# A change to a kernel

A Trainium2 kernel in raw Bass for eight cores. Each change is traced through the code before it is run; then its result is given, and at the end why.

## The inputs

From the reference program:

~~~python
kernel_name = 'mk_macaron_d1_jaxref_1024_02a5f0'
def setup_inputs(seed: int = 0):
    np.random.seed(seed)
    _w = jnp.asarray
    def _L0_attn_setup():
        import jax, jax.numpy as jnp
        import numpy as np
        D_MODEL = 1024
        N_HEADS = 16
        HEAD_DIM = D_MODEL // N_HEADS
        key = jax.random.key(seed)
        ks = jax.random.split(key, 9)
        B, T = (2, 2048)
        s = 1.0 / np.sqrt(D_MODEL)
        x = jax.random.normal(ks[0], (B, T, D_MODEL), dtype=jnp.float32)
        Wq = jax.random.uniform(ks[1], (D_MODEL, D_MODEL), jnp.float32, -s, s)
        bq = jax.random.uniform(ks[2], (D_MODEL,), jnp.float32, -s, s)
        Wk = jax.random.uniform(ks[3], (D_MODEL, D_MODEL), jnp.float32, -s, s)
        bk = jax.random.uniform(ks[4], (D_MODEL,), jnp.float32, -s, s)
        Wv = jax.random.uniform(ks[5], (D_MODEL, D_MODEL), jnp.float32, -s, s)
        bv = jax.random.uniform(ks[6], (D_MODEL,), jnp.float32, -s, s)
        Wp = jax.random.uniform(ks[7], (D_MODEL, D_MODEL), jnp.float32, -s, s)
        bp = jax.random.uniform(ks[8], (D_MODEL,), jnp.float32, -s, s)
        return {'x': x, 'Wq': Wq, 'bq': bq, 'Wk': Wk, 'bk': bk, 'Wv': Wv, 'bv': bv, 'Wp': Wp, 'bp': bp}
    _L0_attn_in = _L0_attn_setup()
    def _L0_ffn_setup():
        import jax, jax.numpy as jnp
        import numpy as np
        E = 8
        K = 2
        D = 1024
        B, N = (4, 4096)
        DC = 512
        key = jax.random.key(seed)
        ks = jax.random.split(key, 6)
        x = jax.random.normal(ks[0], (B, N, D), jnp.float32)
        cond = jax.random.normal(ks[1], (B, N, DC), jnp.float32)
        mask = jnp.ones((B, N), jnp.float32)
        W_shared = jax.random.normal(ks[2], (D, D), jnp.float32) * 0.02
        W_expert = jax.random.normal(ks[3], (D, D), jnp.float32) * 0.02
        W_gate = jax.random.normal(ks[4], (D, E - 1), jnp.float32) * 0.02
        bias = jnp.zeros((D,), jnp.float32)
        return dict(x=x, cond=cond, mask=mask, W_shared=W_shared, W_expert=W_expert, W_gate=W_gate, bias=bias)
    _L0_ffn_in = _L0_ffn_setup()
    _d = {
        "L0_attn_x": _L0_attn_in["x"],
        "L0_attn_Wq": _L0_attn_in["Wq"],
        "L0_attn_bq": _L0_attn_in["bq"],
        "L0_attn_Wk": _L0_attn_in["Wk"],
        "L0_attn_bk": _L0_attn_in["bk"],
        "L0_attn_Wv": _L0_attn_in["Wv"],
        "L0_attn_bv": _L0_attn_in["bv"],
        "L0_attn_Wp": _L0_attn_in["Wp"],
        "L0_attn_bp": _L0_attn_in["bp"],
        "L0_ffn_cond": _L0_ffn_in["cond"],
        "L0_ffn_mask": _L0_ffn_in["mask"],
        "L0_ffn_W_shared": _L0_ffn_in["W_shared"],
        "L0_ffn_W_expert": _L0_ffn_in["W_expert"],
        "L0_ffn_W_gate": _L0_ffn_in["W_gate"],
        "L0_ffn_bias": _L0_ffn_in["bias"],
    }
    _x0 = _d["L0_attn_x"]
    _d["L0_attn_x"] = jax.random.normal(jax.random.fold_in(jax.random.key(seed), 1), (16, 2048, 1024), dtype=_x0.dtype)
    del _x0
    return _d
~~~

## The kernel

This version passes the check below. Parts that the changes do not touch are left out, as marked.

~~~python
import contextlib
import numpy as np
import concourse.bass as bass
import concourse.mybir as mybir
from concourse.bass_utils import run_bass_kernel_spmd
F32 = mybir.dt.float32
BF16 = mybir.dt.bfloat16
AF = mybir.ActivationFunctionType
ALU = mybir.AluOpType
AX = mybir.AxisListType
D = 1024
SEQ = 2048
NSEQ = 2
NCHUNK = 8
NTILE = 32
DCN = 8
HPN = 8
EPS = 1e-5
SCALE = 0.125
BOUND = -0.55 * SCALE
NXA = 6
NXC = 8
NXN = 4
NQK = 4
NST = 6
QUADS_HP = 20
NQUAD = NSEQ * HPN * QUADS_HP
def quad(k):
    hpg, r = divmod(k, QUADS_HP)
    s, hp = divmod(hpg, HPN)
    c = 0
    while r >= 2 * (c + 1):
        r -= 2 * (c + 1)
        c += 1
    return s, hp, c, 2 * r, hpg * 4 + c
def is_first(k):
    return quad(k)[3] == 0
def is_end(k):
    s, hp, c, j, u = quad(k)
    return j == 4 * c + 2
def is_diag(k):
    s, hp, c, j, u = quad(k)
    return j >= 4 * c
def k_off(c, j):
    return max(0, j - 4 * c) * 128
def ffn_order(l, i):
    out = []
    for t in range(4):
        for h in range(2):
            out.append(("f", l, 4 * i + t, h))
        if t:
            out.append(("sx", l, 4 * i + t - 1))
    out.append(("sx", l, 4 * i + 3))
    return out
def qkv_order(i):
    return ([("q", i, hp) for hp in range(HPN)] + [("k", i, hp) for hp in range(HPN)]
            + [("v", 4 * i + t, h) for t in range(4) for h in range(2)])
def a_order():
    parts = [[], []]
    o = parts[0]
# ... lines 61 to 84 left out
    for i in range(1, 9):
        if i == 5:
            o = parts[1]
        x = qkv_order(i - 1)
        aux = {k: [] for k in range(24)}
        if i < 8:
            aux[1].append(("r", 1, i))
            for t in range(4):
                aux[2 + t].append(("a", 1, 4 * i + t))
                aux[6 + t].append(("t", 1, 4 * i + t))
        if i < 7:
            for t in range(4):
                aux[4 + t].append(("ld", 4 * i + 4 + t))
                aux[8 + t].append(("st", 4 * i + 4 + t))
                aux[13 + t].append(("a", 0, 4 * i + 4 + t))
                aux[16 + t].append(("t", 0, 4 * i + 4 + t))
            aux[12].append(("r", 0, i + 1))
            aux[20].append(("ga", 0, i + 1))
            aux[22].append(("gb", 0, i + 1))
        for k, e in enumerate(x):
# ... lines 105 to 109 left out
            if k == 9:
                o.append(("n", 0, i - 1))
            if k == 17:
                o.append(("n", 1, i - 1))
        if i in (4, 8):
            o += [("b1", i // 4 - 1), ("b2", i // 4 - 1)]
        if i < 7:
            o += ffn_order(0, i + 1)
    return parts
def c_order():
    parts = [[], []]
    for i in range(9):
        o = parts[0] if i < 4 else parts[1]
        if i < 8:
            if i in (0, 4):
                o += [("ol", i)] + [("xl", 4 * i + t) for t in range(4)]
            for t in range(4):
                for h in range(2):
                    o.append(("p", 4 * i + t, h))
                    if i and t + h == 1:
                        o.append(("gb" if t else "ga", 1, i - 1))
            if i not in (3, 7):
                o += [("ol", i + 1)]
        rest = [("r", 2, i)] + [("a", 2, 4 * i + t) for t in range(4)] if i < 8 else []
        trs = [("t", 2, 4 * i + t) for t in range(4)] if i < 8 else []
        if i == 8:
            o += [("ga", 1, 7), ("gb", 1, 7)]
        if i:
            for e in ffn_order(1, i - 1):
                o.append(e)
                if e[0] == "f" and rest:
                    o.append(rest.pop(0))
        o += rest + trs
        if i < 7 and i + 1 != 4:
            o += [("xl", 4 * i + 4 + t) for t in range(4)]
    return parts
HEAVY = ("q", "k", "v", "f", "p")
def merge(quads, other, lead, tail):
    out = []
    weight = sum(e[0] in HEAVY for e in other)
    n, done, pos = len(quads) - tail, 0, 0
    while pos < len(other) and done < lead:
        done += other[pos][0] in HEAVY
        out.append(other[pos])
        pos += 1
    base = done
    for m, k in enumerate(quads):
        out.append(("qd", k))
        if k and is_end(k - 1):
            out.append(("oe", quad(k - 1)[4]))
        if k >= 3 and is_end(k - 3):
            out.append(("os", quad(k - 3)[4]))
        if k % QUADS_HP == 1 and (k // QUADS_HP + 1) % HPN:
            out.append(("al", k // QUADS_HP + 1))
        want = min(weight, base + (weight - base) * (m + 1) / n)
        while pos < len(other) and (done < want or other[pos][0] not in HEAVY):
            if other[pos][0] in HEAVY and done + 0.5 > want:
                break
            done += other[pos][0] in HEAVY
            out.append(other[pos])
            pos += 1
        if is_diag(k):
            out.append(("mk", k))
        if k and is_end(k - 1):
            out.append(("bc", quad(k - 1)[4]))
        if pos == len(other) and k // QUADS_HP == HPN - 1 and ("al", HPN) not in out:
            out.append(("al", HPN))
    assert pos == len(other)
    return out
def make_order():
    a0, a1 = a_order()
    c0, c1 = c_order()
    half = NQUAD // 2
    o = a0 + [("al", 0)]
    o += merge(range(half), a1, 6, 12)
    o += merge(range(half, NQUAD), c0, 0, 2)
    last = quad(NQUAD - 1)[4]
    o += [("qd", NQUAD), ("oe", last), ("bc", last), ("os", last)]
    return o + c1
ORDER = make_order()
SHARED = {}
# ... lines 191 to 194 left out
XNUSE = {}
# ... lines 196 to 198 left out
XNENTRY = {v: k for k, v in XNUSE.items()}
def qk_n(i, hp, is_k):
    return 16 * i + 8 * is_k + hp
def build_program():
    nc = bass.Bass("TRN2", target_bir_lowering=False)
    x_in = nc.dram_tensor("x", [NSEQ * SEQ, D], F32, kind="ExternalInput").ap()
    out = nc.dram_tensor("out", [NSEQ * SEQ, D], F32, kind="ExternalOutput").ap()
    wts = nc.dram_tensor("wts", [D, D], F32, kind="ExternalInput").ap()
    wte = nc.dram_tensor("wte", [D, D], F32, kind="ExternalInput").ap()
    wtq = nc.dram_tensor("wtq", [D, D], F32, kind="ExternalInput").ap()
    wtk = nc.dram_tensor("wtk", [D, D], F32, kind="ExternalInput").ap()
    wtv = nc.dram_tensor("wtv", [D, D], F32, kind="ExternalInput").ap()
    wtp = nc.dram_tensor("wtp", [D, D], F32, kind="ExternalInput").ap()
    wg = nc.dram_tensor("wg", [D, 7], F32, kind="ExternalInput").ap()
    b_q = nc.dram_tensor("b_q", [1, D], F32, kind="ExternalInput").ap()
    b_k = nc.dram_tensor("b_k", [1, D], F32, kind="ExternalInput").ap()
    b_v = nc.dram_tensor("b_v", [1, D], F32, kind="ExternalInput").ap()
    b_p = nc.dram_tensor("b_p", [1, D], F32, kind="ExternalInput").ap()
    b_f = nc.dram_tensor("b_f", [1, D], F32, kind="ExternalInput").ap()
    x1d = nc.dram_tensor("x1d", [NTILE, 128, D], F32, kind="Internal").ap()
    qd = nc.dram_tensor("qd", [NSEQ, HPN, 128, SEQ], BF16, kind="Internal").ap()
    kd = nc.dram_tensor("kd", [NSEQ, HPN, 128, SEQ], BF16, kind="Internal").ap()
    vd = nc.dram_tensor("vd", [NSEQ, 16, 128, D], BF16, kind="Internal").ap()
    od = nc.dram_tensor("od", [NSEQ, 4, HPN, 128, 512], BF16, kind="Internal").ap()
    with contextlib.ExitStack() as st:
        def sb(name, shape, dt):
            return st.enter_context(nc.sbuf_tensor(name, shape, dt))
        def sem(name):
            return st.enter_context(nc.semaphore(name))
        WF = sb("WF", [128, DCN, D], BF16)
        WP = sb("WP", [128, DCN, D], BF16)
        WQKV = sb("WQKV", [128, 3, DCN, D], BF16)
        WGT = sb("WGT", [128, DCN, 7], BF16)
        WGS = sb("WGS", [128, DCN, 7], F32)
        BQ = sb("BQ", [128, DCN], F32)
        BK = sb("BK", [128, DCN], F32)
        BV = sb("BV", [128, D], BF16)
        BP = sb("BP", [128, D], BF16)
        BF = sb("BF", [128, D], BF16)
        TRI = sb("TRI", [128, 128], BF16)
        IDE = sb("IDE", [128, 128], BF16)
        ONES = sb("ONES", [128, 128], BF16)
        SEL = sb("SEL", [128, 2, 128], BF16)
        BD = sb("BD", [128, 2, 32], BF16)
        ATT = sb("ATT", [128, 2, 3 * SEQ], BF16)
        PT = sb("PT", [128, 2, 4, 512], BF16)
        OS = sb("OS", [128, 2, 512], F32)
        DSB = sb("DSB", [128, 2, 512], BF16)
        LNR = sb("LNR", [128, 512], F32)
        RR = sb("RR", [128, 2, 512], F32)
        OTT = sb("OTT", [128, 2, 512], BF16)
        XC = sb("XC", [128, NXA, D], F32)
        XN = sb("XN", [128, NXN, D], BF16)
        XT1 = sb("XT1", [128, DCN, 512], BF16)
        XT2 = sb("XT2", [128, 2, DCN, 512], BF16)
        QKS = sb("QKS", [128, NQK, 512], BF16)
        SQ = sb("SQ", [128, 8, 512], BF16)
        VST = sb("VST", [128, 2, D], BF16)
        BNS = sb("BNS", [128, 2, 12], F32)
        MV = sb("MV", [128, 3, 2, 4, 2], F32)
        LV = sb("LV", [128, 3, 4], F32)
        RS = sb("RS", [128, 3, 2, 4], F32)
        GM = sb("GM", [128, 4], F32)
        GD = sb("GD", [128, 4, 8], F32)
        GE = sb("GE", [128, 4, 8], F32)
        G8 = sb("G8", [128, 4, 8], F32)
        GT = sb("GT", [128, 4], F32)
        GR = sb("GR", [128, 4], F32)
        GW = sb("GW", [128, 4, 2], F32)
        GG = sb("GG", [128, 4], F32)
        NQN = sb("NQN", [128, 2, 4], F32)
        NM = sb("NM", [128, 2], F32)
        NV = sb("NV", [128, 1], F32)
        DG = sb("DG", [128, 128], BF16)
        MB = sb("MB", [128, NSEQ, 4, 2], F32)
        PS = st.enter_context(nc.psum_tensor("PS", [128, 8, 512], F32))
        S_BANK, O_BANK, D_BANK, SH_BANK = 0, 4, 5, 6
        OTC = WQKV[:, 0, :, :].rearrange("p c (b f) -> p b c f", b=2)
        XCC = WQKV[:, 1:3, :, :].bitcast(F32).rearrange("p a c f -> p (a c) f").rearrange(
            "p (n m) f -> p n (m f)", n=NXC)
        STG = ATT[:, :, :].bitcast(F32).rearrange("p a f -> p (a f)").rearrange("p (n f) -> p n f", n=NST)
        BST = XT2[:, :, :, :].bitcast(F32).rearrange("p a c f -> p (a c f)").rearrange("p (n f) -> p n f", n=4)
        def xtile(l, n):
            return XC[:, n % NXA, :] if l < 2 else XCC[:, n % NXC, :]
        def sbank(e):
            return PS[:, SH_BANK + SHARED[e][0], :]
# ... lines 285 to 293 left out
        d_v = [sem("d_v%d" % i) for i in range(2)]
        d_al = [sem("d_al%d" % i) for i in range(2)]
        d_os = [sem("d_os%d" % i) for i in range(2)]
        d_ol = [sem("d_ol%d" % i) for i in range(2)]
# ... lines 298 to 300 left out
        p_pv = sem("p_values")
# ... lines 302 to 305 left out
        v_mk = sem("v_mask")
# ... lines 307 to 312 left out
        a_ex = sem("a_exp")
# ... lines 314 to 317 left out
        def filled(e, entry):
            b, m = SHARED[entry]
            e.wait_ge(p_sh[b], m + 1)
        def read_out(e, entry):
            b, m = SHARED[entry]
            e.wait_ge(r_sh[b], m + 1)
        def was_filled(instr, entry):
            instr.then_inc(p_sh[SHARED[entry][0]], 1)
        def was_read(instr, entry):
            instr.then_inc(r_sh[SHARED[entry][0]], 1)
        def diag_units(k):
            full, r = divmod(k, QUADS_HP)
            n = 16 * full
            for kk in range(k - r, k):
                n += 2 * is_diag(kk)
            return n
        def gpsimd_program(e):
            n = 0
            def const(instr):
                nonlocal n
                instr.then_inc(g_c, 1)
                n += 1
                e.wait_ge(g_c, n)
            const(e.memset(TRI[:, :], 0.0))
            const(e.affine_select(out=TRI[:, :], in_=TRI[:, :], compare_op=ALU.is_gt,
                                  fill=1.0, base=0, pattern=[[-1, 128]], channel_multiplier=1))
            const(e.memset(IDE[:, :], 0.0))
            const(e.affine_select(out=IDE[:, :], in_=IDE[:, :], compare_op=ALU.not_equal,
                                  fill=1.0, base=0, pattern=[[-1, 128]], channel_multiplier=1))
            const(e.memset(ONES[:, :], 1.0))
            const(e.memset(SEL[:, :, :], 0.0))
            const(e.memset(SEL[0:64, 0, 0:64], 1.0 / 32))
            const(e.memset(SEL[64:128, 0, 64:128], 1.0 / 32))
            const(e.memset(SEL[0:32, 1, 0:64], 1.0 / 32))
            const(e.memset(SEL[64:96, 1, 64:128], 1.0 / 32))
            const(e.memset(BD[:, :, :], 0.0))
            for b in range(2):
                const(e.memset(BD[0:64, b, 2 * b:2 * b + 1], 1.0))
                const(e.memset(BD[64:128, b, 2 * b + 1:2 * b + 2], 1.0))
            const(e.memset(GE[:, :, :], 0.0))
            assert n == G_CONST
            done = 0
            for en in ORDER:
                if en[0] == "a" and en[1] != 1:
                    l, m = en[1], en[2]
                    e.wait_ge(v_c, V_CONST)
                    e.wait_ge(v_a[l], m + 1)
                    x = xtile(l, m)
                    e.tensor_tensor(x, x, BF[:, :], ALU.add).then_inc(g_b[l], 1)
                elif en[0] == "xl":
                    m = en[1]
                    e.wait_ge(d_xc[m % NXC], 16 * (m // NXC + 1))
                    x = xtile(2, m)
                    e.tensor_tensor(x, x, BP[:, :], ALU.add).then_inc(g_b[1], 1)
                elif en[0] in ("q", "k"):
                    m = qk_n(en[1], en[2], en[0] == "k")
                    read_out(e, en)
                    if m >= 8:
                        filled(e, ("n", (m // 8 - 1) % 2, (m // 8 - 1) // 2))
                    q = QKS[:, m % NQK, :]
                    e.tensor_tensor(SQ[:, m % 8, :], q, q, ALU.mult).then_inc(g_sq, 1)
                elif en[0] == "bc":
                    u = en[1]
                    e.wait_ge(a_rc, u + 1)
                    e.wait_ge(v_oe, u + 1)
                    if u >= 2:
                        e.wait_ge(d_os[u % 2], 16 * (u // 2))
                    e.tensor_tensor(OTT[:, u % 2, :], OS[:, u % 2, :], RR[:, u % 2, :],
                                    ALU.mult).then_inc(g_ot, 1)
        G_CONST = 16
        V_CONST = 3
        def sync_program(e):
# ... lines 390 to 396 left out
            for en in ORDER:
# ... lines 398 to 433 left out
                elif en[0] == "v" and en[2] == 1:
# ... lines 435 to 437 left out
                    e.dma_start(out=vd[m // 16, m % 16], in_=VST[:, m % 2, :]).then_inc(d_v[m % 2], 16)
                elif en[0] == "al":
                    hpg = en[1]
                    s, hp = divmod(hpg, HPN)
                    if hp == 0:
                        last = qk_n(4 * s + 3, HPN - 1, 1)
                        for b in range(NQK):
                            e.wait_ge(d_qk[b], 16 * ((last - b) // NQK + 1))
                        for b in range(2):
                            e.wait_ge(d_v[b], 16 * 8 * (s + 1))
                    if hpg == 0:
                        e.wait_ge(a_wc, 32)
                    if hpg >= 2:
                        e.wait_ge(p_pv, QUADS_HP * (hpg - 1))
                    a = ATT[:, hpg % 2, :]
                    e.dma_start(out=a[:, 0:SEQ], in_=qd[s, hp]).then_inc(d_al[hpg % 2], 16)
                    e.dma_start(out=a[:, SEQ:2 * SEQ], in_=kd[s, hp]).then_inc(d_al[hpg % 2], 16)
                    e.dma_start(out=a[:, 2 * SEQ:3 * SEQ].rearrange("p (j f) -> p j f", j=16),
                                in_=vd[s, :, :, hp * 128:(hp + 1) * 128].rearrange(
                                    "j p f -> p j f")).then_inc(d_al[hpg % 2], 16)
                elif en[0] == "os":
                    u = en[1]
                    hpg, c = divmod(u, 4)
                    s, hp = divmod(hpg, HPN)
                    e.wait_ge(g_ot, u + 1)
                    e.dma_start(out=od[s, c, hp], in_=OTT[:, u % 2, :]).then_inc(d_os[u % 2], 16)
                elif en[0] == "ol":
                    i = en[1]
                    s, c = divmod(i, 4)
                    u = (s * HPN + HPN - 1) * 4 + c
# ... lines 468 to 472 left out
                    e.dma_start(out=OTC[:, i % 2, :, :],
                                in_=od[s, c].rearrange("h p f -> p h f")).then_inc(d_ol[i % 2], 16)
# ... lines 475 to 483 left out
        def tensor_program(e):
            e.wait_ge(g_c, G_CONST)
            e.wait_ge(v_c, V_CONST)
            def bank_free(en):
                b, m = SHARED[en]
                if m:
                    e.wait_ge(r_sh[b], m)
            def scores(k):
                s, hp, c, j, u = quad(k)
                a = ATT[:, (s * HPN + hp) % 2, :]
                if k % QUADS_HP == 0:
                    hpg = s * HPN + hp
                    e.wait_ge(d_al[hpg % 2], 48 * (hpg // 2 + 1))
                for m in range(2):
                    off = k_off(c, j + m)
                    if k:
                        e.wait_ge(a_ex, 2 * (k - 1) + m + 1)
                    for h in range(2):
                        i = e.matmul(PS[:, S_BANK + 2 * m + h, off:512],
                                     a[64 * h:64 * h + 64, SEQ + (j + m) * 128:SEQ + (j + m + 1) * 128],
                                     a[64 * h:64 * h + 64, c * 512 + off:(c + 1) * 512],
                                     start=True, stop=True)
                    i.then_inc(p_qk, 1)
            def values(k):
                s, hp, c, j, u = quad(k)
                end = 4 * c + 3
                a = ATT[:, (s * HPN + hp) % 2, :]
                e.wait_ge(a_ex, 2 * k + 2)
                if is_diag(k):
                    e.wait_ge(v_mk, diag_units(k) + 2)
                if j == 0 and u:
                    e.wait_ge(v_oe, u)
                for m in range(2):
                    off = k_off(c, j + m)
                    v = 2 * SEQ + (j + m) * 128
                    for h in range(2):
                        e.matmul(PS[64 * h:64 * h + 64, O_BANK, off:512],
                                 a[:, v + 64 * h:v + 64 * h + 64], PT[:, k % 2, 2 * m + h, off:512],
                                 start=(j + m == 0), stop=(j + m == end))
                for m in range(2):
                    off = k_off(c, j + m)
                    for h in range(2):
                        g = 2 * h + (m if c else 0)
                        i = e.matmul(PS[32 * g:32 * g + 32, D_BANK, off:512], ONES[:, 0:32],
                                     PT[:, k % 2, 2 * m + h, off:512],
                                     start=(j == 0 and (m == 0 or c > 0)),
                                     stop=(j + m >= end - (1 if c else 0)))
                i.then_inc(p_pv, 1)
            for en in ORDER:
                kind = en[0]
                if kind == "qd":
# ... lines 535 to 537 left out
                    if k:
                        values(k - 1)
# ... lines 540 to 608 left out
                elif kind == "bc":
# ... lines 610 to 612 left out
                    was_filled(e.matmul(sbank(en), SEL[:, 0 if u % 4 else 1, :], DSB[:, u % 2, :],
# ... lines 614 to 626 left out
        def vector_program(e):
            nch = 0
            def step(instr):
                nonlocal nch
                instr.then_inc(v_ch, 1)
                nch += 1
                e.wait_ge(v_ch, nch)
            def stats(l, n):
                i, t = divmod(n, 4)
                x = xtile(l, n)
                e.bn_stats(BNS[:, n % 2, 0:6], x[:, 0:512])
                step(e.bn_stats(BNS[:, n % 2, 6:12], x[:, 512:1024]))
                e.bn_aggr(MV[:, l, i % 2, t, :], BNS[:, n % 2, :]).then_inc(v_s[l], 1)
# ... lines 640 to 645 left out
            for en in ORDER:
# ... lines 647 to 728 left out
                elif kind == "n":
                    w, i = en[1], en[2]
                    filled(e, en)
                    was_read(e.reduce_max(NQN[:, w, i % 4:i % 4 + 1], sbank(en), axis=AX.X), en)
                elif kind == "b1":
                    read_out(e, ("n", 1, 4 * en[1] + 3))
                    step(e.tensor_reduce(NM[:, :], NQN[:, :, :], axis=AX.X, op=ALU.max))
                    step(e.tensor_scalar(NV[:, :], NM[:, 0:1], NM[:, 1:2], BOUND, ALU.add, ALU.mult))
                    e.tensor_scalar(DG[:, :], IDE[:, :], NV[:, 0:1], None, ALU.mult).then_inc(v_dg, 1)
                elif kind == "b2":
                    s = en[1]
                    filled(e, en)
                    i = e.tensor_reduce(MB[:, s, :, :],
# ... lines 742 to 744 left out
                elif kind == "mk":
                    k = en[1]
                    s, hp, c, j, u = quad(k)
                    for m in range(2):
                        off = k_off(c, j + m)
                        e.wait_ge(a_ex, 2 * k + m + 1)
                        p = PT[:, k % 2, 2 * m:2 * m + 2, off:off + 128]
                        e.tensor_tensor(p, p, TRI[:, :].unsqueeze(1).broadcast_to([128, 2, 128]),
                                        ALU.mult).then_inc(v_mk, 1)
                elif kind == "oe":
                    u = en[1]
                    k = (u // 4) * QUADS_HP + (2, 6, 12, 20)[u % 4]
                    e.wait_ge(p_pv, k)
# ... lines 758 to 771 left out
        def scalar_program(e):
            nch = 0
            for en in ORDER:
# ... lines 775 to 792 left out
                elif kind == "qd" and en[1] < NQUAD:
                    k = en[1]
                    s, hp, c, j, u = quad(k)
                    if k == 0 or k == NQUAD // 2:
                        read_out(e, ("b2", s))
                    for m in range(2):
                        off = k_off(c, j + m)
                        e.wait_ge(p_qk, 2 * k + m + 1)
                        if k >= 2:
                            e.wait_ge(p_pv, k - 1)
                        e.activation(PT[:, k % 2, 2 * m:2 * m + 2, off:512],
                                     PS[:, S_BANK + 2 * m:S_BANK + 2 * m + 2, off:512], AF.Exp,
                                     bias=MB[:, s, hp % 4, hp // 4:hp // 4 + 1], scale=SCALE).then_inc(a_ex, 1)
# ... lines 806 to 815 left out
        EPSC = EPS
# ... lines 817 to 823 left out
_NC_CACHE = {}
def _get_nc():
    if "nc" not in _NC_CACHE:
        _NC_CACHE["nc"] = build_program()
    return _NC_CACHE["nc"]
# ... lines 829 to 848 left out
    return np.concatenate(outs, axis=0)
def kernel(**inputs):
    return run_sharded(inputs["L0_attn_x"], inputs)
~~~

## The check

Each version is built for the chip and then run in the instruction-level simulator with its race detector on. The run must end, and the outputs must be finite and agree with the reference within bounds. A version can fail by a data race, a semaphore race, a deadlock, NaN or inf, wrong values, a read of memory that it has not written, or a refusal by the build. The simulator fills memory that was never written with NaN and refuses most reads of bytes that still belong to an earlier tile. The race detector takes semaphore waits and drains, with what follows from them, as order. Queue order serves between TensorE's matmuls and transposes, except in the row-tile case below; on another engine it does not order a compute instruction's write after an earlier compute instruction's read, whatever the distance. It also counts as data races, when nothing orders them, two engines on one PSUM bank and 32-partition quadrant, reads included; two matmuls from different row tiles of one tiling mode into one bank and quadrant; and two Pool instructions in which different Q7 cores both read or both write the same 16 partitions, the cores being counted from each operand's start partition. A wait on an engine's compute instruction covers its earlier compute instructions. Most reads of SBUF or PSUM bytes last written under another tensor's name are refused, padding included.

## Change 1, to the kernel above

~~~diff
--- before.py
+++ after.py
@@ -23,24 +23,32 @@
 NXN = 4
 NQK = 4
 NST = 6
-QUADS_HP = 20
-NQUAD = NSEQ * HPN * QUADS_HP
-def quad(k):
-    hpg, r = divmod(k, QUADS_HP)
-    s, hp = divmod(hpg, HPN)
-    c = 0
-    while r >= 2 * (c + 1):
-        r -= 2 * (c + 1)
-        c += 1
-    return s, hp, c, 2 * r, hpg * 4 + c
-def is_first(k):
-    return quad(k)[3] == 0
+QUADS = [(i // 4, i % 4, hp, j, i * HPN + hp) for i in range(NCHUNK) for hp in range(HPN)
+         for j in range(0, 4 * (i % 4) + 4, 2)]
+NQUAD = len(QUADS)
+NUNIT = NCHUNK * HPN
+START = [0] * (NUNIT + 1)
+DIAG = [0] * (NQUAD + 1)
+for _k, _q in enumerate(QUADS):
+    START[_q[4] + 1] = _k + 1
+    DIAG[_k + 1] = DIAG[_k] + 2 * (_q[3] >= 4 * _q[1])
+LAG = 2
+RING = 10240
+LOC, PRED = [], []
+for _u in range(NUNIT):
+    _size = 512 + 1024 * (_u // HPN % 4 + 1)
+    _best = None
+    for _pos in [RING - _size, 0] + [e for _, e in LOC[-4:]]:
+        if _pos + _size <= RING:
+            _v = max([-1, _u - 4] + PRED[-1:] + [v for v in range(_u) if LOC[v][0] < _pos + _size and _pos < LOC[v][1]])
+            if _best is None or _v < _best[0]:
+                _best = (_v, _pos)
+    LOC.append((_best[1], _best[1] + _size))
+    PRED.append(_best[0])
 def is_end(k):
-    s, hp, c, j, u = quad(k)
-    return j == 4 * c + 2
+    return 0 <= k < NQUAD and k + 1 == START[QUADS[k][4] + 1]
 def is_diag(k):
-    s, hp, c, j, u = quad(k)
-    return j >= 4 * c
+    return 0 <= k < NQUAD and DIAG[k + 1] > DIAG[k]
 def k_off(c, j):
     return max(0, j - 4 * c) * 128
 def ffn_order(l, i):
@@ -56,8 +64,7 @@
     return ([("q", i, hp) for hp in range(HPN)] + [("k", i, hp) for hp in range(HPN)]
             + [("v", 4 * i + t, h) for t in range(4) for h in range(2)])
 def a_order():
-    parts = [[], []]
-    o = parts[0]
+    o = []
     o += [("ld", n) for n in range(4)]
     o += [("wl", j) for j in range(NST)]
     o += [("st", n) for n in range(4)] + [("r", 0, 0)] + [("a", 0, n) for n in range(4)]
@@ -82,110 +89,130 @@
         if e[0] == "f":
             j = cast.pop(0)
             o += [("wc", j), ("wl", j + NST)]
-    for i in range(1, 9):
-        if i == 5:
-            o = parts[1]
-        x = qkv_order(i - 1)
+    for i in range(NCHUNK):
         aux = {k: [] for k in range(24)}
-        if i < 8:
-            aux[1].append(("r", 1, i))
+        if i < 7:
+            aux[1].append(("r", 1, i + 1))
             for t in range(4):
-                aux[2 + t].append(("a", 1, 4 * i + t))
-                aux[6 + t].append(("t", 1, 4 * i + t))
-        if i < 7:
+                aux[2 + t].append(("a", 1, 4 * i + 4 + t))
+                aux[6 + t].append(("t", 1, 4 * i + 4 + t))
+        if i < 6:
             for t in range(4):
-                aux[4 + t].append(("ld", 4 * i + 4 + t))
-                aux[8 + t].append(("st", 4 * i + 4 + t))
-                aux[13 + t].append(("a", 0, 4 * i + 4 + t))
-                aux[16 + t].append(("t", 0, 4 * i + 4 + t))
-            aux[12].append(("r", 0, i + 1))
-            aux[20].append(("ga", 0, i + 1))
-            aux[22].append(("gb", 0, i + 1))
-        for k, e in enumerate(x):
+                aux[4 + t].append(("ld", 4 * i + 8 + t))
+                aux[8 + t].append(("st", 4 * i + 8 + t))
+                aux[13 + t].append(("a", 0, 4 * i + 8 + t))
+                aux[16 + t].append(("t", 0, 4 * i + 8 + t))
+            aux[12].append(("r", 0, i + 2))
+            aux[20].append(("ga", 0, i + 2))
+            aux[22].append(("gb", 0, i + 2))
+        for k, e in enumerate(qkv_order(i)):
             o.append(e)
             if cast:
                 j = cast.pop(0)
                 o += [("wc", j), ("wl", j + NST)]
             o += aux[k]
             if k == 9:
-                o.append(("n", 0, i - 1))
+                o.append(("n", 0, i))
             if k == 17:
-                o.append(("n", 1, i - 1))
-        if i in (4, 8):
-            o += [("b1", i // 4 - 1), ("b2", i // 4 - 1)]
+                o.append(("n", 1, i))
+            if k == 19:
+                o.append(("b1", i))
+            if k == 21:
+                o.append(("b2", i))
+        if i < 6:
+            o += ffn_order(0, i + 2)
+    return o
+def c_order():
+    o = []
+    for i in range(NCHUNK):
+        before, after = [], []
+        if i == 0:
+            o += [("xl", t) for t in range(4)]
+        if i:
+            f = ffn_order(1, i - 1)
+            half = len(f) // 2 if i == 7 else 0
+            before, after = f[:half], f[half:]
+            if i == 7:
+                before = [("ga", 1, 6), ("gb", 1, 6)] + before
+        if i in (0, 7):
+            o += [("ol", i)]
+        o += before
+        for t in range(4):
+            for h in range(2):
+                o.append(("p", 4 * i + t, h))
+                if 0 < i < 7 and t + h == 1:
+                    o.append(("gb" if t else "ga", 1, i - 1))
+        if i < 6:
+            o += [("ol", i + 1)]
+        rest = [("r", 2, i)] + [("a", 2, 4 * i + t) for t in range(4)]
+        for e in after:
+            o.append(e)
+            if e[0] == "f" and rest:
+                o.append(rest.pop(0))
+        o += rest + [("t", 2, 4 * i + t) for t in range(4)]
         if i < 7:
-            o += ffn_order(0, i + 1)
-    return parts
-def c_order():
-    parts = [[], []]
-    for i in range(9):
-        o = parts[0] if i < 4 else parts[1]
-        if i < 8:
-            if i in (0, 4):
-                o += [("ol", i)] + [("xl", 4 * i + t) for t in range(4)]
-            for t in range(4):
-                for h in range(2):
-                    o.append(("p", 4 * i + t, h))
-                    if i and t + h == 1:
-                        o.append(("gb" if t else "ga", 1, i - 1))
-            if i not in (3, 7):
-                o += [("ol", i + 1)]
-        rest = [("r", 2, i)] + [("a", 2, 4 * i + t) for t in range(4)] if i < 8 else []
-        trs = [("t", 2, 4 * i + t) for t in range(4)] if i < 8 else []
-        if i == 8:
-            o += [("ga", 1, 7), ("gb", 1, 7)]
-        if i:
-            for e in ffn_order(1, i - 1):
-                o.append(e)
-                if e[0] == "f" and rest:
-                    o.append(rest.pop(0))
-        o += rest + trs
-        if i < 7 and i + 1 != 4:
             o += [("xl", 4 * i + 4 + t) for t in range(4)]
-    return parts
+    return o + [("ga", 1, 7), ("gb", 1, 7)] + ffn_order(1, 7)
 HEAVY = ("q", "k", "v", "f", "p")
-def merge(quads, other, lead, tail):
+def make_order():
+    other = a_order() + c_order()
     out = []
-    weight = sum(e[0] in HEAVY for e in other)
-    n, done, pos = len(quads) - tail, 0, 0
-    while pos < len(other) and done < lead:
-        done += other[pos][0] in HEAVY
-        out.append(other[pos])
-        pos += 1
-    base = done
-    for m, k in enumerate(quads):
+    state = {"k": 0, "avail": 0, "acc": 0.0, "al": 0, "before": 0}
+    def loads():
+        u = state["al"]
+        while u < NUNIT and START[u + 1] <= state["avail"] and START[PRED[u] + 1] <= max(0, state["k"] - LAG):
+            out.append(("al", u))
+            u += 1
+        state["al"] = u
+    def step():
+        k = state["k"]
+        state["k"] += 1
         out.append(("qd", k))
-        if k and is_end(k - 1):
-            out.append(("oe", quad(k - 1)[4]))
-        if k >= 3 and is_end(k - 3):
-            out.append(("os", quad(k - 3)[4]))
-        if k % QUADS_HP == 1 and (k // QUADS_HP + 1) % HPN:
-            out.append(("al", k // QUADS_HP + 1))
-        want = min(weight, base + (weight - base) * (m + 1) / n)
-        while pos < len(other) and (done < want or other[pos][0] not in HEAVY):
-            if other[pos][0] in HEAVY and done + 0.5 > want:
-                break
-            done += other[pos][0] in HEAVY
-            out.append(other[pos])
-            pos += 1
-        if is_diag(k):
-            out.append(("mk", k))
-        if k and is_end(k - 1):
-            out.append(("bc", quad(k - 1)[4]))
-        if pos == len(other) and k // QUADS_HP == HPN - 1 and ("al", HPN) not in out:
-            out.append(("al", HPN))
-    assert pos == len(other)
+        v = k - LAG
+        if is_end(v):
+            out.append(("oe", QUADS[v][4]))
+        if is_diag(k - 1):
+            out.append(("mk", k - 1))
+        loads()
+        return [("bc", QUADS[v][4])] if is_end(v) else []
+    heavy = [e[0] in HEAVY for e in other]
+    first = other.index(("v", 3, 1))
+    end = len(other) - 1
+    left = 24
+    while left:
+        left -= heavy[end]
+        end -= 1
+    total = sum(heavy[first + 1:end + 1])
+    p = hold = 0
+    late = []
+    def flush():
+        nonlocal late
+        out.extend(late)
+        late = [("os", e[1]) for e in late if e[0] == "bc"]
+    for n, e in enumerate(other):
+        if e[0] == "ol":
+            while ("os", HPN * e[1] + HPN - 1) not in out:
+                if not late:
+                    late = step()
+                flush()
+        out.append(e)
+        if e[0] in HEAVY:
+            flush()
+        if e[0] == "v" and e[1] % 4 == 3 and e[2] == 1:
+            state["avail"] = START[HPN * (e[1] // 4) + HPN]
+            loads()
+            hold, state["before"] = 3, START[HPN * (e[1] // 4)]
+        if n > first and heavy[n]:
+            p += 1
+            hold -= 1
+            todo = NQUAD - state["k"]
+            rate = todo / max(1, total - p + 1)
+            state["acc"] = min(state["acc"] + rate, 2.0)
+            while state["acc"] >= 1 and state["k"] < state["avail"] and (
+                    hold <= 0 or state["k"] < state["before"]):
+                state["acc"] -= 1
+                late += step()
     return out
-def make_order():
-    a0, a1 = a_order()
-    c0, c1 = c_order()
-    half = NQUAD // 2
-    o = a0 + [("al", 0)]
-    o += merge(range(half), a1, 6, 12)
-    o += merge(range(half, NQUAD), c0, 0, 2)
-    last = quad(NQUAD - 1)[4]
-    o += [("qd", NQUAD), ("oe", last), ("bc", last), ("os", last)]
-    return o + c1
 ORDER = make_order()
 SHARED = {}
 for _e in ORDER:
@@ -218,8 +245,8 @@
     x1d = nc.dram_tensor("x1d", [NTILE, 128, D], F32, kind="Internal").ap()
     qd = nc.dram_tensor("qd", [NSEQ, HPN, 128, SEQ], BF16, kind="Internal").ap()
     kd = nc.dram_tensor("kd", [NSEQ, HPN, 128, SEQ], BF16, kind="Internal").ap()
-    vd = nc.dram_tensor("vd", [NSEQ, 16, 128, D], BF16, kind="Internal").ap()
-    od = nc.dram_tensor("od", [NSEQ, 4, HPN, 128, 512], BF16, kind="Internal").ap()
+    vd = nc.dram_tensor("vd", [NSEQ, HPN, 128, 16, 128], BF16, kind="Internal").ap()
+    od = nc.dram_tensor("od", [NCHUNK, HPN, 128, 512], BF16, kind="Internal").ap()
     with contextlib.ExitStack() as st:
         def sb(name, shape, dt):
             return st.enter_context(nc.sbuf_tensor(name, shape, dt))
@@ -240,7 +267,7 @@
         ONES = sb("ONES", [128, 128], BF16)
         SEL = sb("SEL", [128, 2, 128], BF16)
         BD = sb("BD", [128, 2, 32], BF16)
-        ATT = sb("ATT", [128, 2, 3 * SEQ], BF16)
+        ATT = sb("ATT", [128, NST * 2 * D], BF16)
         PT = sb("PT", [128, 2, 4, 512], BF16)
         OS = sb("OS", [128, 2, 512], F32)
         DSB = sb("DSB", [128, 2, 512], BF16)
@@ -266,20 +293,30 @@
         GR = sb("GR", [128, 4], F32)
         GW = sb("GW", [128, 4, 2], F32)
         GG = sb("GG", [128, 4], F32)
-        NQN = sb("NQN", [128, 2, 4], F32)
-        NM = sb("NM", [128, 2], F32)
+        NQN = sb("NQN", [128, 2, NCHUNK], F32)
+        NM = sb("NM", [128, 1], F32)
         NV = sb("NV", [128, 1], F32)
         DG = sb("DG", [128, 128], BF16)
-        MB = sb("MB", [128, NSEQ, 4, 2], F32)
+        MB = sb("MB", [128, NCHUNK, 4, 2], F32)
         PS = st.enter_context(nc.psum_tensor("PS", [128, 8, 512], F32))
         S_BANK, O_BANK, D_BANK, SH_BANK = 0, 4, 5, 6
         OTC = WQKV[:, 0, :, :].rearrange("p c (b f) -> p b c f", b=2)
         XCC = WQKV[:, 1:3, :, :].bitcast(F32).rearrange("p a c f -> p (a c) f").rearrange(
             "p (n m) f -> p n (m f)", n=NXC)
-        STG = ATT[:, :, :].bitcast(F32).rearrange("p a f -> p (a f)").rearrange("p (n f) -> p n f", n=NST)
+        STG = ATT[:, :].bitcast(F32).rearrange("p (n f) -> p n f", n=NST)
         BST = XT2[:, :, :, :].bitcast(F32).rearrange("p a c f -> p (a c f)").rearrange("p (n f) -> p n f", n=4)
         def xtile(l, n):
             return XC[:, n % NXA, :] if l < 2 else XCC[:, n % NXC, :]
+        def qtile(u):
+            return ATT[:, LOC[u][0]:LOC[u][0] + 512]
+        def ktile(u):
+            return ATT[:, LOC[u][0] + 512:(LOC[u][0] + LOC[u][1] + 512) // 2]
+        def vtile(u):
+            return ATT[:, (LOC[u][0] + LOC[u][1] + 512) // 2:LOC[u][1]]
+        def ptile(k):
+            if k % 3 < 2:
+                return PT[:, k % 3, :, :]
+            return ATT[:, RING:RING + 2048].rearrange("p (a f) -> p a f", a=4)
         def sbank(e):
             return PS[:, SH_BANK + SHARED[e][0], :]
         g_c = sem("g_const")
@@ -292,7 +329,7 @@
         d_o = [sem("d_o%d" % i) for i in range(NXC)]
         d_qk = [sem("d_qk%d" % i) for i in range(NQK)]
         d_v = [sem("d_v%d" % i) for i in range(2)]
-        d_al = [sem("d_al%d" % i) for i in range(2)]
+        d_al = [sem("d_al%d" % i) for i in range(4)]
         d_os = [sem("d_os%d" % i) for i in range(2)]
         d_ol = [sem("d_ol%d" % i) for i in range(2)]
         p_sh = [sem("p_sh%d" % i) for i in range(2)]
@@ -325,12 +362,6 @@
             instr.then_inc(p_sh[SHARED[entry][0]], 1)
         def was_read(instr, entry):
             instr.then_inc(r_sh[SHARED[entry][0]], 1)
-        def diag_units(k):
-            full, r = divmod(k, QUADS_HP)
-            n = 16 * full
-            for kk in range(k - r, k):
-                n += 2 * is_diag(kk)
-            return n
         def gpsimd_program(e):
             n = 0
             def const(instr):
@@ -435,43 +466,41 @@
                     m = en[1]
                     read_out(e, ("v", m, 0))
                     read_out(e, en)
-                    e.dma_start(out=vd[m // 16, m % 16], in_=VST[:, m % 2, :]).then_inc(d_v[m % 2], 16)
+                    e.dma_start(out=vd[m // 16, :, :, m % 16, :].rearrange("h p f -> p h f"),
+                                in_=VST[:, m % 2, :].rearrange("p (h f) -> p h f", h=HPN)).then_inc(d_v[m % 2], 16)
                 elif en[0] == "al":
-                    hpg = en[1]
-                    s, hp = divmod(hpg, HPN)
+                    u = en[1]
+                    i, hp = divmod(u, HPN)
+                    s, c = divmod(i, 4)
                     if hp == 0:
-                        last = qk_n(4 * s + 3, HPN - 1, 1)
+                        last = qk_n(i, HPN - 1, 1)
                         for b in range(NQK):
                             e.wait_ge(d_qk[b], 16 * ((last - b) // NQK + 1))
                         for b in range(2):
-                            e.wait_ge(d_v[b], 16 * 8 * (s + 1))
-                    if hpg == 0:
+                            e.wait_ge(d_v[b], 16 * 2 * (i + 1))
+                    if u == 0:
                         e.wait_ge(a_wc, 32)
-                    if hpg >= 2:
-                        e.wait_ge(p_pv, QUADS_HP * (hpg - 1))
-                    a = ATT[:, hpg % 2, :]
-                    e.dma_start(out=a[:, 0:SEQ], in_=qd[s, hp]).then_inc(d_al[hpg % 2], 16)
-                    e.dma_start(out=a[:, SEQ:2 * SEQ], in_=kd[s, hp]).then_inc(d_al[hpg % 2], 16)
-                    e.dma_start(out=a[:, 2 * SEQ:3 * SEQ].rearrange("p (j f) -> p j f", j=16),
-                                in_=vd[s, :, :, hp * 128:(hp + 1) * 128].rearrange(
-                                    "j p f -> p j f")).then_inc(d_al[hpg % 2], 16)
+                    if PRED[u] >= 0:
+                        e.wait_ge(p_pv, START[PRED[u] + 1])
+                    w = (c + 1) * 512
+                    e.dma_start(out=qtile(u), in_=qd[s, hp, :, c * 512:w]).then_inc(d_al[u % 4], 16)
+                    e.dma_start(out=ktile(u), in_=kd[s, hp, :, 0:w]).then_inc(d_al[u % 4], 16)
+                    e.dma_start(out=vtile(u).rearrange("p (j f) -> p j f", f=128),
+                                in_=vd[s, hp, :, 0:4 * c + 4, :]).then_inc(d_al[u % 4], 16)
                 elif en[0] == "os":
                     u = en[1]
-                    hpg, c = divmod(u, 4)
-                    s, hp = divmod(hpg, HPN)
                     e.wait_ge(g_ot, u + 1)
-                    e.dma_start(out=od[s, c, hp], in_=OTT[:, u % 2, :]).then_inc(d_os[u % 2], 16)
+                    e.dma_start(out=od[u // HPN, u % HPN], in_=OTT[:, u % 2, :]).then_inc(d_os[u % 2], 16)
                 elif en[0] == "ol":
                     i = en[1]
-                    s, c = divmod(i, 4)
-                    u = (s * HPN + HPN - 1) * 4 + c
+                    u = i * HPN + HPN - 1
                     e.wait_ge(d_os[u % 2], 16 * (u // 2 + 1))
                     e.wait_ge(d_os[(u - 1) % 2], 16 * ((u - 1) // 2 + 1))
                     filled(e, ("v", NTILE - 1, 1))
                     if i >= 2:
                         filled(e, ("p", 4 * (i - 2) + 3, 1))
                     e.dma_start(out=OTC[:, i % 2, :, :],
-                                in_=od[s, c].rearrange("h p f -> p h f")).then_inc(d_ol[i % 2], 16)
+                                in_=od[i].rearrange("h p f -> p h f")).then_inc(d_ol[i % 2], 16)
                 elif en[0] == "xl":
                     m = en[1]
                     filled(e, ("v", NTILE - 1, 1))
@@ -489,43 +518,42 @@
                 if m:
                     e.wait_ge(r_sh[b], m)
             def scores(k):
-                s, hp, c, j, u = quad(k)
-                a = ATT[:, (s * HPN + hp) % 2, :]
-                if k % QUADS_HP == 0:
-                    hpg = s * HPN + hp
-                    e.wait_ge(d_al[hpg % 2], 48 * (hpg // 2 + 1))
+                s, c, hp, j, u = QUADS[k]
+                q, kk = qtile(u), ktile(u)
+                if k == START[u]:
+                    e.wait_ge(d_al[u % 4], 48 * (u // 4 + 1))
                 for m in range(2):
                     off = k_off(c, j + m)
                     if k:
                         e.wait_ge(a_ex, 2 * (k - 1) + m + 1)
                     for h in range(2):
                         i = e.matmul(PS[:, S_BANK + 2 * m + h, off:512],
-                                     a[64 * h:64 * h + 64, SEQ + (j + m) * 128:SEQ + (j + m + 1) * 128],
-                                     a[64 * h:64 * h + 64, c * 512 + off:(c + 1) * 512],
+                                     kk[64 * h:64 * h + 64, (j + m) * 128:(j + m + 1) * 128],
+                                     q[64 * h:64 * h + 64, off:512],
                                      start=True, stop=True)
                     i.then_inc(p_qk, 1)
             def values(k):
-                s, hp, c, j, u = quad(k)
+                s, c, hp, j, u = QUADS[k]
                 end = 4 * c + 3
-                a = ATT[:, (s * HPN + hp) % 2, :]
+                vv = vtile(u)
                 e.wait_ge(a_ex, 2 * k + 2)
                 if is_diag(k):
-                    e.wait_ge(v_mk, diag_units(k) + 2)
+                    e.wait_ge(v_mk, DIAG[k + 1])
                 if j == 0 and u:
                     e.wait_ge(v_oe, u)
                 for m in range(2):
                     off = k_off(c, j + m)
-                    v = 2 * SEQ + (j + m) * 128
+                    v = (j + m) * 128
                     for h in range(2):
                         e.matmul(PS[64 * h:64 * h + 64, O_BANK, off:512],
-                                 a[:, v + 64 * h:v + 64 * h + 64], PT[:, k % 2, 2 * m + h, off:512],
+                                 vv[:, v + 64 * h:v + 64 * h + 64], ptile(k)[:, 2 * m + h, off:512],
                                  start=(j + m == 0), stop=(j + m == end))
                 for m in range(2):
                     off = k_off(c, j + m)
                     for h in range(2):
                         g = 2 * h + (m if c else 0)
                         i = e.matmul(PS[32 * g:32 * g + 32, D_BANK, off:512], ONES[:, 0:32],
-                                     PT[:, k % 2, 2 * m + h, off:512],
+                                     ptile(k)[:, 2 * m + h, off:512],
                                      start=(j == 0 and (m == 0 or c > 0)),
                                      stop=(j + m >= end - (1 if c else 0)))
                 i.then_inc(p_pv, 1)
@@ -535,8 +563,8 @@
                     k = en[1]
                     if k < NQUAD:
                         scores(k)
-                    if k:
-                        values(k - 1)
+                    if LAG <= k < NQUAD + LAG:
+                        values(k - LAG)
                 elif kind == "t":
                     l, n = en[1], en[2]
                     r = XNUSE[("a", l, n)] % NXN
@@ -610,7 +638,7 @@
                     u = en[1]
                     bank_free(en)
                     e.wait_ge(v_oe, u + 1)
-                    was_filled(e.matmul(sbank(en), SEL[:, 0 if u % 4 else 1, :], DSB[:, u % 2, :],
+                    was_filled(e.matmul(sbank(en), SEL[:, 0 if u // HPN % 4 else 1, :], DSB[:, u % 2, :],
                                         start=True, stop=True), en)
                 elif kind == "p":
                     n, h = en[1], en[2]
@@ -729,32 +757,31 @@
                 elif kind == "n":
                     w, i = en[1], en[2]
                     filled(e, en)
-                    was_read(e.reduce_max(NQN[:, w, i % 4:i % 4 + 1], sbank(en), axis=AX.X), en)
+                    was_read(e.reduce_max(NQN[:, w, i:i + 1], sbank(en), axis=AX.X), en)
                 elif kind == "b1":
-                    read_out(e, ("n", 1, 4 * en[1] + 3))
-                    step(e.tensor_reduce(NM[:, :], NQN[:, :, :], axis=AX.X, op=ALU.max))
-                    step(e.tensor_scalar(NV[:, :], NM[:, 0:1], NM[:, 1:2], BOUND, ALU.add, ALU.mult))
+                    i = en[1]
+                    read_out(e, ("n", 1, i))
+                    step(e.tensor_reduce(NM[:, :], NQN[:, 1, i // 4 * 4:i + 1], axis=AX.X, op=ALU.max))
+                    step(e.tensor_scalar(NV[:, :], NQN[:, 0, i:i + 1], NM[:, 0:1], BOUND, ALU.add, ALU.mult))
                     e.tensor_scalar(DG[:, :], IDE[:, :], NV[:, 0:1], None, ALU.mult).then_inc(v_dg, 1)
                 elif kind == "b2":
-                    s = en[1]
                     filled(e, en)
-                    i = e.tensor_reduce(MB[:, s, :, :],
+                    i = e.tensor_reduce(MB[:, en[1], :, :],
                                         sbank(en)[:, 0:128].rearrange("p (a r) -> p a r", r=32)[:, :, 0:4].rearrange(
                                             "p a (b h) -> p a b h", h=2), axis=AX.X, op=ALU.min)
                     was_read(i, en)
                 elif kind == "mk":
                     k = en[1]
-                    s, hp, c, j, u = quad(k)
+                    c, j = QUADS[k][1], QUADS[k][3]
                     for m in range(2):
                         off = k_off(c, j + m)
                         e.wait_ge(a_ex, 2 * k + m + 1)
-                        p = PT[:, k % 2, 2 * m:2 * m + 2, off:off + 128]
+                        p = ptile(k)[:, 2 * m:2 * m + 2, off:off + 128]
                         e.tensor_tensor(p, p, TRI[:, :].unsqueeze(1).broadcast_to([128, 2, 128]),
                                         ALU.mult).then_inc(v_mk, 1)
                 elif kind == "oe":
                     u = en[1]
-                    k = (u // 4) * QUADS_HP + (2, 6, 12, 20)[u % 4]
-                    e.wait_ge(p_pv, k)
+                    e.wait_ge(p_pv, START[u + 1])
                     if u >= 2:
                         e.wait_ge(g_ot, u - 1)
                         filled(e, ("bc", u - 2))
@@ -792,17 +819,17 @@
                     e.activation(GE[:, :, 0:7], GD[:, :, 0:7], AF.Exp).then_inc(a_ge, 1)
                 elif kind == "qd" and en[1] < NQUAD:
                     k = en[1]
-                    s, hp, c, j, u = quad(k)
-                    if k == 0 or k == NQUAD // 2:
-                        read_out(e, ("b2", s))
+                    s, c, hp, j, u = QUADS[k]
+                    if k == START[u // HPN * HPN]:
+                        read_out(e, ("b2", u // HPN))
                     for m in range(2):
                         off = k_off(c, j + m)
                         e.wait_ge(p_qk, 2 * k + m + 1)
-                        if k >= 2:
-                            e.wait_ge(p_pv, k - 1)
-                        e.activation(PT[:, k % 2, 2 * m:2 * m + 2, off:512],
+                        if k > LAG:
+                            e.wait_ge(p_pv, k - LAG)
+                        e.activation(ptile(k)[:, 2 * m:2 * m + 2, off:512],
                                      PS[:, S_BANK + 2 * m:S_BANK + 2 * m + 2, off:512], AF.Exp,
-                                     bias=MB[:, s, hp % 4, hp // 4:hp // 4 + 1], scale=SCALE).then_inc(a_ex, 1)
+                                     bias=MB[:, u // HPN, hp % 4, hp // 4:hp // 4 + 1], scale=SCALE).then_inc(a_ex, 1)
                 elif kind == "bc":
                     u = en[1]
                     filled(e, en)
~~~

### Trace

1. The diff, in order.
- `QUADS`/`START`/`DIAG` replace `quad`. Quads now run chunk, then head pair, then j, with unit `u = i*8+hp`. `LOC`/`PRED` place units in a ring of 10240 elements, and `LAG = 2`.
- `a_order` and `c_order` become single lists; `b1`/`b2` run per chunk; `make_order` is rewritten.
- `vd` and `od` get new layouts. `ATT` is flat, with `qtile`/`ktile`/`vtile` and a third P slot at ATT[10240:12288]. `NQN`, `NM` and `MB` are resized.
- `d_al` has 4 semaphores; `al`/`os`/`ol` are reindexed; `scores`, `values`, `bc`, `b1`, `b2`, `mk`, `oe` and the exp follow.

2. Counts. Chunks c=0..3 have 2, 4, 6, 8 quads per unit, so NQUAD = 2*8*20 = 320, with 64 units. START[1]=2, START[8]=16, START[16]=48, START[64]=320. `DIAG[k+1]` includes quad k's own two masks. `values` waits for `DIAG[k+1]`, which equals the old `diag_units(k)+2`.

3. Tile widths. The size is 512+1024(c+1). `ktile` runs from L0+512 to the midpoint of L0+512 and L1, which is 512(c+1) wide. `vtile` has the same width, and (4c+4)*128 matches the DMA. The P slot is 2048 = 4*512 elements and ends at 12288 = 6*2*1024, the size of ATT.

4. Can a unit's load wait for the unit just before it? Its own scores would then block the values it needs. Placement by hand:
- u0 @8704, u1 @0, u2 @1536, u3 @3072 have PRED -1. u4 @8704 (0), u5 @0 (1), u6 @4608 (2), u7 @1536 (3).
- u8 @7680 (4), u9 @3072 (6), u10 @0 (7), u11 @7680 (8), u12 @2560 (9), u13 @5120 (9), u14 @0 (10), u15 @7680 (11).
- u16 @2560 (13), u17 @6656 (15), u18 @0 (16), u19 @6656 (17), then alternating with PRED u-2.
- u24 @0 (22), u25 @5632 (23), alternating to u31 (29).
- u32 @0 (30), u33 @1536 (30), u34 @3072 (30), u35 @8704 (31), u36 @0 (32), u37 @4608 (33), u38 @1536 (34), u39 @8704 (35).
- u40 @6144 (36), u41 @3072 (37), u42 @0 (38), u43 @7680 (40), u44 @2560 (41), u45 @5120 (41), u46 @0 (42), u47 @7680 (43). From here the layout repeats that of u14/u15.

PRED never exceeds u-2.

5. Is `al` placed before its `qd`? With PRED = u-2, `loads()` needs k-2 >= START[u-1]. The shortest unit has 2 quads, so k = START[u] suffices, and the step of quad START[u]-1 emits it in time. At that point `values` has run through k-2 in ORDER, which gives exactly the awaited `p_pv`. No cycle forms.

6. Does the reload race with readers? `wait_ge(p_pv, START[PRED[u] + 1])` follows the last `values` of every overlapping unit, and a wait covers earlier TensorE work, scores included. `d_al[u % 4]`: the floor u-4 in PRED means unit u is consumed before u+4's DMAs are issued, so 48*(u//4+1) cannot be met by mixed increments.

7. DRAM order. `al` with hp==0 waits for `d_qk` through 16i+15 (16*(4i+4) on each) and `d_v` at 32(i+1), which is two tiles per buffer per chunk. The lines where later stores wait for the staging slots are left out. For `vd`, [8,128,128] as p h f matches VST as [128,8,128], and the read [128,4c+4,128] matches `vtile`. `od[i]` as p h f is [128,8,512], matching OTC.

8. The third P slot over the old staging area: who still reads STG? `al` 0 waits for `a_wc` 32; its DMAs release the scores, and `p_qk` releases exp 2, so the chain reaches ScalarE through semaphores. Some `wc` may follow `al` 0 in ORDER. A `wc` itself does not wait for `al`, and one risk is a needed `wl` behind it. The length of `cast` is in the left-out part of `a_order`; the 24 pops in chunk 0 follow the unguarded pops per "f", and with 32 casts and at least eight of those the list ends by index 23, its last loads issued six casts earlier. That is consistent, though not fully shown.

9. P slot reuse: exp k writes slot k%3 and waits for `p_pv >= k-2`, that is values(k-3), the previous owner. `k > LAG` starts at k=3. values(k-3) had waited for its mask. Scores k wait for exp k-1, which needs values(k-4), issued in qd k-2. Forward only.

10. `oe`, `bc`, `os`. `oe` u follows qd START[u+1]+1, where values of the unit's last quad runs; the next unit's first values comes one qd later, so `v_oe >= u` is met from earlier ORDER. `oe` u also needs `bc` u-2. `acc` is capped at 2, so at most two steps fall between flushes, and unit ends lie at least two quads apart; `bc` u-2 has been flushed. `os` u-2 is placed before `bc` u, as `late` lists `os` first.

11. The tail: `ol` 7 forces steps until `os` 63. That runs qd 320 and 321; `values(k - LAG)` is allowed below 322, `is_end(319)` fires at k=321, and mk 319 comes at k=320. All 64 units finish. `ol` i+1 refills OTC after p of chunk i-1, and `ol` 7 after p of chunk 5.

12. `c_order`: xl 4i+4+t reuses the slots of tiles 4i-4+t, whose `sx` closes in ffn(1,i-1) earlier in group i. In group 7 half of ffn(1,6) moves ahead of the p entries, with `ga`/`gb` 6 first and t(2,24..27) done in group 6. r/a/t of chunk 7 still follow or interleave as before. `a_order` is the old sequence with i shifted by one.

13. Bias. `b1` adds this chunk's q maximum to the k maximum over the chunks so far, which are all the keys it attends. Each unit uses one bias, so it cancels in the softmax. NM and NV each pass `step`. Is the next NV write ordered after DG's read? `read_out` on ("n",1,i+1) is a later VectorE instruction, and a wait covers earlier ones. MB has a slice per chunk, and exp waits for `b2` at each chunk start. The operands are SBUF [128,1] fp32.

14. Unit type: `u // HPN % 4` is c, so SEL 1 goes to c=0 as required. The rest of `oe` is left out; u=0 was c=0 before too, so the first read of bank 5 sees the same written quadrants.

15. Space in bytes per partition. The large tensors through VST, with constants, come to 210704; statistics 432, gates 480, NQN/NM/NV/DG/MB 584. The total is 212200, up 220, against about 208 KiB. Even 64-byte padding of the small tensors adds about 540, so it fits. The SBUF page of the Trainium skill gives about 208 KiB usable.

16. Weighing: no fault is found. The riskiest new access is the ring reload in ATT, closed by `START[PRED[u] + 1]` with PRED at most u-2. Residual doubt lies in left-out lines that might assume the old unit numbering. The forecast is a pass.

Verdict before the run: it passes the check (chance of passing: 87 in 100).

### Result

The version passed the check. It also gave the right result on a Trainium2 chip.

## Why change 1 passed

A near version deadlocked:

~~~text
DeadlockException: Deadlock detected!
simulate(): machine quiescent with 5 timeline(s) still parked — deadlock:
  Core 0: PE waits for SP, SP waits for ACT, ACT waits for PE.
  Core 0: PE is stuck at I-4025 (EventSemaphore, just before kernel.py:530): d_al1 (Sem144) is 288 and must be >= 336. SP I-17134 (DMACopy, kernel.py:486) would add 16, but comes 3 instructions after I-17131, where SP is stuck; 29 more instructions would add to it.
[cut]
~~~

From that version to this one:

~~~diff
--- before.py
+++ after.py
@@ -39,5 +39,5 @@
     _size = 512 + 1024 * (_u // HPN % 4 + 1)
     _best = None
-    for _pos in [0] + [e for _, e in LOC[-4:]]:
+    for _pos in [RING - _size, 0] + [e for _, e in LOC[-4:]]:
         if _pos + _size <= RING:
             _v = max([-1, _u - 4] + PRED[-1:] + [v for v in range(_u) if LOC[v][0] < _pos + _size and _pos < LOC[v][1]])
~~~

The easiest place to break is the ring placement. `scores` waits for `d_al` at a unit's first quad, and `al` waits for `p_pv` at `START[PRED[u] + 1]`. If `PRED[u]` is u-1, the load needs values that the PE issues only after the scores that need the load. That rule comes from the code.

The kept line is `for _pos in [RING - _size, 0] + [e for _, e in LOC[-4:]]:`. Chunk-3 units take 4608 elements of 10240. With `RING - _size` they alternate at 0 and 5632, so `PRED` is u-2.

Without it, recounting gives u23 at 0 to 3584 and u24 at 3584 to 8192. Unit 25 fits only at 0 or 3584, both overlapping u24, so `PRED[25]` is 24.

The message agrees: 336 on `d_al1` is 48*(25//4+1), and 288 means unit 21 was the last loaded on that semaphore. The named copy plus 29 more make 30 increments, the ten units 25, 29 and so on to 61. In `ORDER`, al 25 comes after qd 105, while the PE blocks at qd 104 with 102 values of the needed 104. The cycle's SP and ACT waits lie in earlier entries; which ones the message does not name.

The trace in hindsight. The forecast was right. Steps 4 and 5 decided it: step 4 asked whether a load can wait for the unit just before it, and its placements recount correctly, with `PRED` at most u-2 throughout. Step 12 has one false sentence: "`a_order` is the old sequence with i shifted by one". `b1` and `b2` moved from twice in all to once per chunk, after entries 19 and 21, as step 1 had noted. Step 8 rested on the left-out `cast` list, and step 14 on the left-out rest of `oe`. Step 7 left the staging waits unseen. The pass settles those doubts for this version in the simulator, and the chip run gave the right result.

To carry over. When variable-size tiles are placed in a ring at build time, compute each tile's latest overlapping predecessor at every size change, and check that it is not the unit whose remaining work is queued behind the new tile's first use.
